# A change to a kernel

A Trainium2 kernel in raw Bass for eight cores. Each change is traced through the code before it is run; then its result is given, and at the end why.

## The inputs

The reference program's inputs, by name, type and shape, before any split over the cores:

~~~text
x: float32 [64, 64, 256]
ctx_2048: float32 [64, 64, 256]
L0_xattn_ln_w: float32 [256]
L0_xattn_ln_b: float32 [256]
L0_xattn_wq: float32 [2048, 256]
L0_xattn_wq_scale: float32 []
L0_xattn_q_in_scale: float32 [256]
L0_xattn_wqx: float32 [2048, 256]
L0_xattn_wqx_scale: float32 []
L0_xattn_qx_in_scale: float32 [256]
L0_xattn_wk: float32 [1024, 256]
L0_xattn_wk_scale: float32 []
L0_xattn_k_in_scale: float32 [256]
L0_xattn_wv: float32 [1024, 256]
L0_xattn_wv_scale: float32 []
L0_xattn_v_in_scale: float32 [256]
L0_xattn_w_kv_x: float32 [2048, 256]
L0_xattn_qln_w: float32 [128]
L0_xattn_qln_b: float32 [128]
L0_xattn_kln_w: float32 [128]
L0_xattn_kln_b: float32 [128]
L0_xattn_qxln_w: float32 [128]
L0_xattn_qxln_b: float32 [128]
L0_xattn_kxln_w: float32 [128]
L0_xattn_kxln_b: float32 [128]
L0_xattn_wproj: float32 [256, 4096]
L0_xattn_proj_w_scale: float32 []
L0_xattn_proj_in_scale: float32 []
L0_xattn_proj_smooth: float32 [4096]
L0_ffn_gate_w: float32 [8, 256]
L0_ffn_w1: float32 [8, 256, 176]
L0_ffn_w3: float32 [8, 256, 176]
L0_ffn_w2: float32 [8, 176, 256]
L0_ffn_sw1: float32 [256, 352]
L0_ffn_sw3: float32 [256, 352]
L0_ffn_sw2: float32 [352, 256]
~~~

## The kernel

This version passes the check below. Parts that the changes do not touch are left out, as marked.

~~~python
from contextlib import ExitStack
import concourse.bass as bass
from concourse import mybir
F32 = mybir.dt.float32
F16 = mybir.dt.float16
BF16 = mybir.dt.bfloat16
U16 = mybir.dt.uint16
ALU = mybir.AluOpType
ACT = mybir.ActivationFunctionType
AX = mybir.AxisListType
P = 128
H = 256
KC = H // P
NH, G = 16, 8
E, I, SI = 8, 176, 352
# ... lines 16 to 19 left out
BLK = 512
# ... lines 21 to 50 left out
def bass_xattn_moe(nc, x, cond, w_blocks, kv_blocks, proj_blocks, w1T, w3T, w2, gateT, vecs, out):
    es = ExitStack()
    with es:
        def sb(name, shape, dt=F32):
            return es.enter_context(nc.sbuf_tensor(name, shape, dt))
        def sem(name):
            return es.enter_context(nc.semaphore(name))
# ... lines 58 to 89 left out
        zln = sb("zln", [P, H])
        zT = sb("zT", [P, KC, P])
        condT = sb("condT", [P, KC, P])
        xs = sb("xs", [P, 4, KC, P], BF16)
        xm = sb("xm", [P, 4, KC, P], BF16)
        xq = sb("xq", [P, 4, KC, P], BF16)
        xp = sb("xp", [P, 4, 2, KC, P], F16)
        raw = sb("raw", [P, 2, 12, P])
        stats = sb("stats", [P, 2, 12, 6])
        st_a = sb("st_a", [P, 12])
        st_b = sb("st_b", [P, 12])
        minus_mean = sb("minus_mean", [P, 2, 12])
        shift = sb("shift", [P, 2, 12])
        rstd = sb("rstd", [P, 2, 12])
        qkT = sb("qkT", [P, 12, P])
        vals = sb("vals", [P, 4, BLK])
        smax = sb("smax", [P, 8])
        shifted = sb("shifted", [P, 8, 64])
        ex = sb("ex", [P, 8, 64])
# ... lines 109 to 115 stand in the diff
        x1 = sb("x1", [P, H])
        x1keep = sb("x1keep", [P, H])
        f_stat = sb("f_stat", [P, 6])
        f_mv = sb("f_mv", [P, 2])
        f_r = sb("f_r", [P, 1])
        xn = sb("xn", [P, H])
        xnT = sb("xnT", [P, 2, KC, P])
        g_col = sb("g_col", [P, 8])
        g_sh = sb("g_sh", [P, E])
        g_ex = sb("g_ex", [P, E])
        g_sc = sb("g_sc", [P, E])
        g_gt = sb("g_gt", [P, E, E])
        g_eq = sb("g_eq", [P, E, E])
        g_rank = sb("g_rank", [P, E])
        g_sel = sb("g_sel", [P, E])
        comb = sb("comb", [P, E])
        rest = sb("rest", [P, E])
        comb3 = sb("comb3", [P, 4, 32], BF16)
        combT = sb("combT", [P, P], BF16)
        combs = sb("combs", [P, 2 * NU, P])
        th = sb("th", [P, DEPTH, 2, P])
# ... lines 137 to 144 stand in the diff
        s_wp = [sem(f"wproj_in{j}") for j in range(4)]
        s_up = sem("wup_in")
        in_abs_ready, abs_turned, peak_spread = sem("in_abs_ready"), sem("abs_turned"), sem("peak_spread")
        const_step = sem("const_step")
        tab_step = sem("tab_step")
        pad_zeroed = sem("pad_zeroed")
        apart = sem("apart")
        x_in, c_in, r_in, out_sent = sem("x_in"), sem("cond_in"), sem("res_in"), sem("out_sent")
        z_transposed, c_transposed = sem("z_transposed"), sem("cond_transposed")
        proj_done, qk_transposed, scores_done = sem("proj_done"), sem("qk_transposed"), sem("scores_done")
        p_transposed, pv_done, o_done = sem("p_transposed"), sem("pv_done"), sem("o_done")
        xn_transposed, gate_done, comb_transposed = sem("xn_transposed"), sem("gate_done"), sem("comb_transposed")
        spread_done, up_done, down_done = sem("spread_done"), sem("up_done"), sem("down_done")
        zT_ready, condT_ready, raw_ready, v_ready = sem("zT_ready"), sem("condT_ready"), sem("raw_ready"), sem("v_ready")
        qkT_ready, exp_done, pT_ready, cat_scaled = sem("qkT_ready"), sem("exp_done"), sem("pT_ready"), sem("cat_scaled")
        xnT_ready, gexp_done, combT_ready = sem("xnT_ready"), sem("gate_exp_done"), sem("combT_ready")
        combs_ready, tanh_done = sem("combs_ready"), sem("tanh_done")
        first_in = sem("first_in")
        ln1_step, xqkv_step, xx_step = sem("ln1_step"), sem("xqkv_step"), sem("xx_step")
# ... lines 164 to 169 left out
        def by(per, t, k):
            return max(0, min(per * t + k, per * TILES))
        def has(t, j=0):
            return 0 <= 4 * t + j < QUADS
        def ffn(t):
            return 0 <= t < TILES
        def in_drain(f):
            return f >= TILES - 2
        def last_tile(f):
            return f == TILES - 1
        def ups(f, j, place):
            if not ffn(f):
                return ()
            return (UP_AT_LAST if last_tile(f) else UP_AT_DRAIN if in_drain(f) else UP_AT).get((j, place), ())
        def gates(f, j, place):
            if not ffn(f):
                return ()
            return (GATE_AT_LAST if last_tile(f) else GATE_AT_DRAIN if in_drain(f) else UP_AT).get((j, place), ())
        def tanhs(f, j, place):
            if not ffn(f):
                return ()
            return (TANH_AT_LAST if last_tile(f) else TANH_AT_DRAIN if in_drain(f) else UP_AT).get((j, place), ())
        def earlier(u):
            return u + DEPTH * ((NU - 1 - u) // DEPTH)
        def downs(f, j, place):
# ... lines 195 to 202 stand in the diff
            banks = (V_BANK, P_BANK[1], P_BANK[0], H_BANK) if last_tile(f) else (H_BANK, *P_BANK) if in_drain(f) else (H_BANK,)
            return bank[banks[u % len(banks)]]
        def run(eng, step):
            for j in (0, 1, 2, 3):
                step(-1, j)
            for t in range(TILES + 2):
                for j in range(4):
                    step(t, j)
        def spread_to(f, q, a, b):
            where = (T_BANK[0], S_BANK, T_BANK[1], T_BANK[0]) if last_tile(f) else (T_BANK[0], Y_BANK, T_BANK[0], T_BANK[0])
            return bank[where[q]][:, P * a:P * b]
        block = es.enter_context(nc.Block())
        @block.sync
        def _(sp):
            sp.dma_start(xin[:, :], x[0:P, :]).then_inc(x_in, 16)
            sp.dma_start(vec[:, :], vecs).then_inc(s_vec, 16)
            def load_kv(h):
                for v in range(2):
                    sp.dma_start(w_kv[:, h, v, :, :], kv_blocks[2 * h + v, :, :].rearrange("p (c n) -> p c n", c=KC))\
# ... lines 222 to 260 left out
        def _(pool):
            done = [0]
            def made(instruction):
                instruction.then_inc(const_step, 1)
                done[0] += 1
                pool.wait_ge(const_step, done[0])
# ... lines 267 to 272 left out
            made(pool.memset(minus_half[:, :], -0.5))
            load_attn(0, 0)
            load_attn(0, 1)
            def identity(m):
                made(pool.memset(m[:, :], 0.0))
                made(pool.affine_select(out=m[:, :], in_=m[:, :], compare_op=ALU.not_equal, fill=1.0, base=0,
                                        pattern=[[-1, P]], channel_multiplier=1))
            identity(ident)
            def expert_band(q):
                rows = expert_rows[32 * q:32 * q + 32, :]
                made(pool.affine_select(out=rows, in_=rows, compare_op=ALU.is_ge, fill=0.0, base=0,
                                        pattern=[[1, 2 * NU * P]], channel_multiplier=-I))
                made(pool.affine_select(out=rows, in_=rows, compare_op=ALU.is_ge, fill=0.0, base=I - 1,
                                        pattern=[[-1, 2 * NU * P]], channel_multiplier=I))
            def setup_later(t, j):
                if (t, j) == (-1, 0):
                    made(pool.memset(eps_head[:, :, :], P * EPS))
                    load_attn(0, 2)
                    load_attn(0, 3)
                if (t, j) == (-1, 1):
                    for blk in range(4):
                        load_attn(1, blk)
                if (t, j) == (-1, 2):
                    load_attn(2, 1)
                    load_attn(2, 2)
# ... lines 298 to 305 stand in the diff
                if (t, j) == (0, 2):
                    load_proj(2)
                    load_proj(3)
                if (t, j) == (0, 3):
                    made(pool.memset(expert_rows[:, :], 1.0))
                    expert_band(0)
                if (t, j) == (1, 0):
                    pool.wait_ge(ln1_pow, by(2, t + 1, 2))
                    identity(ident16)
                    expert_band(1)
                if (t, j) == (1, 1):
                    pool.wait_ge(p_ready, by(4, t, j))
                    expert_band(2)
                if (t, j) == (1, 2):
                    made(pool.memset(tri[:, :, :], 1.0))
                    pool.wait_ge(p_ready, by(4, t, j))
                    made(pool.affine_select(out=tri[:, :, :], in_=tri[:, :, :], compare_op=ALU.is_ge, fill=0.0, base=-1,
                                            pattern=[[1, E], [-1, E]], channel_multiplier=0))
                    made(pool.memset(comb3[:, :, :], 0.0))
                    made(pool.memset(comb3[:, 0, E:NE], 0.5))
# ... lines 326 to 329 left out
            def step(t, j):
# ... lines 331 to 347 left out
                if has(t, j):
# ... lines 349 to 351 left out
                    t2, j2 = back(t, j, 2)
                    pool.wait_ge(xhat_ready, by(4, t2, j2 + 1))
                    pool.wait_ge(xhat_act, by(4, t2, j2 + 1))
# ... lines 355 to 379 left out
                t1, j1 = back(t, j, 1)
                if has(t1, j1):
                    pool.wait_ge(exp_done, by(4, t1, j1 + 1))
                    pool.wait_ge(soft_step, by(16, t1, 4 * j1 + 4))
                    t2, j2 = back(t, j, 2)
                    pool.wait_ge(p_transposed, by(4, t2, j2 + 1))
# ... lines 386 to 403 left out
        def _(act):
            act.wait_ge(const_step, 1)
            act.activation(g_ex[:, :], minus_half[:, 0:E], ACT.Exp)
            act.wait_ge(tab_step, 1)
            def step(t, j):
                b = j % 2
                t1, j1 = back(t, j, 1)
                t2, j2 = back(t, j, 2)
                cross1 = j1 >= 2
                def evac_T(blk):
                    ln = (V_KXLN if cross1 else V_KLN) if blk == 0 else (V_QXLN if cross1 else V_QLN)
                    act.wait_ge(qk_transposed, by(12, t1, 3 * j1 + blk + 1))
                    if blk == 0:
                        act.wait_ge(scores_done, by(4, t2, j2 + 1))
                    tb = T_BANK[blk % 2]
                    act.activation(qkT[:, 4 * blk:4 * blk + 4, :].rearrange("p a b -> p (a b)"), bank[tb][:, :],
                                   ACT.Identity, scale=ln_scale[:, (ln - V_QLN) // 2:(ln - V_QLN) // 2 + 1],
                                   bias=vec[:, ln + 1:ln + 2]).then_inc(qkT_ready, 1)
                def evac_raw(blk):
                    act.wait_ge(proj_done, by(16, t, 4 * j + blk + 1))
                    act.wait_ge(qk_transposed, by(12, t2, 3 * j2 + blk + 1))
                    act.activation(raw[:, b, 4 * blk:4 * blk + 4, :].rearrange("p a b -> p (a b)"),
                                   bank[P_BANK[blk % 2]][:, :], ACT.Copy).then_inc(raw_ready, 1)
                def evac_values():
# ... lines 428 to 434 stand in the diff
                    if q == 0:
                        act.wait_ge(act_ready, by(NU, t - 3, NU))
                    n = min(4, 2 * NU - 4 * q)
                    act.wait_ge(spread_done, by(NB, t - 2, q + 1))
                    act.activation(combs[:, 4 * q:4 * q + n, :].rearrange("p c n -> p (c n)"),
                                   spread_to(t - 2, q, 0, n), ACT.Copy).then_inc(combs_ready, 1)
# ... lines 441 to 452 stand in the diff
                    f = t - 2
                    for u in tanhs(f, j, place):
                        act.wait_ge(up_done, by(NU, f, u + 1))
                        if u >= DEPTH:
                            act.wait_ge(gated, by(14, f, 2 * (u - DEPTH) + 1))
                        else:
                            act.wait_ge(gated, by(14, f - 1, 2 * earlier(u) + 1))
                        act.activation(th[:, u % DEPTH, :, :].rearrange("p c n -> p (c n)"), up_bank(f, u)[:, 0:256], ACT.Tanh,
                                       scale=0.5).then_inc(tanh_done, 1)
                if has(t, j):
                    evac_raw(0)
                if has(t1, j1):
                    evac_T(0)
                if has(t, j):
                    evac_raw(1)
                if has(t1, j1):
                    evac_T(1)
                if has(t, j):
                    evac_raw(2)
                if has(t1, j1):
                    evac_T(2)
                if ffn(t - 2) and not last_tile(t - 2) and j == 1:
                    spread_out(1)
                tanh("early")
                if ffn(t - 1) and j == 3:
                    act.wait_ge(xn_transposed, by(1, t - 1, 1))
                    act.wait_ge(up_done, by(NU, t - 3, NU))
                    act.activation(xnT[:, (t - 1) % 2, :, :].rearrange("p c n -> p (c n)"), bank[T_BANK[0]][:, 0:H],
                                   ACT.Copy).then_inc(xnT_ready, 1)
# ... lines 482 to 491 stand in the diff
                    act.wait_ge(xqkv_step, by(8, t, 1))
                    for c in range(KC):
                        last = act.activation(zT[:, c, :], bank[T_BANK[0]][:, c * P:c * P + P], ACT.Identity,
                                              scale=vec[:, V_LNW + c:V_LNW + c + 1], bias=vec[:, V_LNB + c:V_LNB + c + 1])
                    last.then_inc(zT_ready, 1)
                if has(t) and j == 0:
                    act.wait_ge(c_transposed, by(1, t, 1))
                    act.wait_ge(proj_done, by(16, t - 1, 16))
                    act.activation(condT[:, :, :].rearrange("p c n -> p (c n)"), bank[T_BANK[0]][:, 0:H],
                                   ACT.Copy).then_inc(condT_ready, 1)
                if j == 0:
                    scale_cat(0)
# ... lines 504 to 510 stand in the diff
                    act.activation(ex[:, :, :], shifted[:, :, :], ACT.Exp, scale=SCALE).then_inc(exp_done, 1)
                if j > 0:
                    evac_values()
                if j > 0:
                    scale_cat(0)
                if last_tile(t - 2) and j == 0:
                    spread_out(0)
                    spread_out(1)
                    spread_out(2)
                tanh("mid")
                if ffn(t - 2) and not last_tile(t - 2) and j == 0:
                    spread_out(0)
                if j == 0:
                    evac_values()
                if ffn(t - 1) and j == 3:
                    act.wait_ge(gate_step, by(17, t - 1, 2))
                    act.activation(g_ex[:, :], g_sh[:, :], ACT.Exp).then_inc(gexp_done, 1)
                if ffn(t - 2) and not last_tile(t - 2) and j == 1:
# ... lines 529 to 541 stand in the diff
        def _(dve):
            dve.memset(w_up[:, :, :, FI:256 * NU], 0.0).then_inc(pad_zeroed, 1)
            dve.memset(w_down[96:128, 2 * NU - 1, :], 0.0).then_inc(pad_zeroed, 1)
            in_scales = vec[:, V_IN:V_IN + 8].rearrange("p (a c) -> p a c", c=KC)
            def peaks():
                dve.wait_ge(s_vec, 16)
                dve.tensor_reduce(in_abs[:, :], in_scales, AX.X, ALU.max, apply_absolute_value=True).then_inc(in_abs_ready, 1)
                dve.reciprocal(inv_in[:, :], vec[:, V_IN:V_IN + 8])
                dve.reciprocal(inv_smooth[:, :], vec[:, V_SMOOTH:V_SMOOTH + 32])
                dve.tensor_scalar(ln_scale[:, :], vec[:, V_QLN:V_QLN + 8:2], float(P) ** 0.5, None, ALU.mult)
                dve.tensor_tensor(out_scale[:, :], vec[:, V_PW:V_PW + 1], vec[:, V_PI:V_PI + 1], ALU.mult).then_inc(tab_step, 1)
                dve.wait_ge(abs_turned, 1)
                dve.tensor_reduce(peak_row[:, :], bank[S_BANK][0:4, 0:P], AX.X, ALU.max).then_inc(tab_step, 1)
                dve.wait_ge(tab_step, 2)
                dve.tensor_copy(peak_rows[:, :], peak_row[:, :].broadcast_to([4, P])).then_inc(tab_step, 1)
            def tables():
                dve.wait_ge(peak_spread, 1)
                dve.tensor_scalar(in_peak[:, :], bank[S_BANK][:, P:P + 4], 1e-30, None, ALU.max).then_inc(tab_step, 1)
                dve.wait_ge(tab_step, 4)
# ... lines 561 to 569 left out
                dve.wait_ge(const_step, 4)
# ... lines 571 to 616 left out
            def step(t, j):
                b = j % 2
                t1, j1 = back(t, j, 1)
                t2, j2 = back(t, j, 2)
                t3, j3 = back(t, j, 3)
# ... lines 622 to 625 left out
                if has(t3, j3):
                    t4, j4 = back(t, j, 4)
                    clip, binade, magic, push, pull = quantise(
                        quant_step, t3, cat[:, :, :].rearrange(flat), catm[:, :, :].rearrange(flat),
                        catq[:, :, :].rearrange(flat), 20, 5 * j3,
                        lambda: dve.wait_ge(o_done, by(4, t4, j4 + 1)))
                def head_stats(blk):
# ... lines 633 to 635 left out
                    if blk == 0:
                        dve.wait_ge(rstd_step, by(44, t2, 11 * j2 + 11))
# ... lines 638 to 649 left out
                def finish(f):
# ... lines 651 to 654 left out
                    dve.tensor_tensor(yout[:, :], bank[Y_BANK][:, 0:H], (x1 if last_tile(f) else x1keep)[:, :], ALU.add)\
# ... lines 656 to 661 left out
                sc = bank[S_BANK][:, :].rearrange("p (g t) -> p g t", t=64)
# ... lines 663 to 692 left out
                    whole = "p a b c -> p (a b c)"
                    xclip, xbinade, xmagic, xpush, xpull = quantise(
                        xqkv_step, t + 1, xs[:, 0:3].rearrange(whole), xm[:, 0:3].rearrange(whole),
                        xq[:, 0:3].rearrange(whole), 8, 1, nothing)
                if has(t) and j == 0:
                    xclip, xbinade, xmagic, xpush, xpull = quantise(
                        xx_step, t, xs[:, 3].rearrange(flat), xm[:, 3].rearrange(flat),
                        xq[:, 3].rearrange(flat), 8, 1, nothing)
                    xhi, xlo = split_input(xx_step, t, (TX,))
                yhi = ylo = nothing
                if has(t) and has(t + 1) and j == 3:
                    yhi, ylo = split_input(xqkv_step, t + 1, (TQ, TK, TV))
                due = ffn(t - 2) and j == 0
                def rank_greater():
                    if due:
                        dve.wait_ge(gate_step, by(17, t - 2, 5))
                        dve.tensor_tensor(g_gt[:, :, :], sc_f, sc_e, ALU.is_gt).then_inc(gate_step, 1)
                def rank_equal():
                    if due:
# ... lines 712 to 718 stand in the diff
                    if due:
                        dve.wait_ge(gate_step, by(17, t - 2, 8))
                        dve.tensor_tensor(g_gt[:, :, :], g_gt[:, :, :], g_eq[:, :, :], ALU.add).then_inc(gate_step, 1)
                def rank_sum():
                    if due:
                        dve.wait_ge(gate_step, by(17, t - 2, 9))
                        dve.tensor_reduce(g_rank[:, :], g_gt[:, :, :], AX.X, ALU.add).then_inc(gate_step, 1)
                def select():
                    if due:
                        dve.wait_ge(gate_step, by(17, t - 2, 10))
                        dve.scalar_tensor_tensor(g_sel[:, :], g_rank[:, :], 1.5, g_sc[:, :], ALU.is_lt,
                                                 ALU.mult).then_inc(gate_step, 1)
                def select_sum():
                    if due:
                        dve.wait_ge(gate_step, by(17, t - 2, 11))
                        dve.tensor_reduce(g_col[:, 3:4], g_sel[:, :], AX.X, ALU.add).then_inc(gate_step, 1)
                def select_inverse():
                    if due:
                        dve.wait_ge(gate_step, by(17, t - 2, 12))
# ... lines 738 to 742 left out
                def weights_high():
                    if due:
                        dve.wait_ge(gate_step, by(17, t - 2, 14))
                        dve.wait_ge(comb_transposed, by(1, t - 3, 1))
                        dve.tensor_copy(comb3[:, 0, 0:E], comb[:, :]).then_inc(gate_step, 1)
                def weights_rest():
                    if due:
                        dve.wait_ge(gate_step, by(17, t - 2, 15))
                        dve.tensor_tensor(rest[:, :], comb[:, :], comb3[:, 0, 0:E], ALU.subtract).then_inc(gate_step, 1)
                def weights_middle():
                    if due:
                        dve.wait_ge(gate_step, by(17, t - 2, 16))
                        dve.tensor_copy(comb3[:, 1, 0:E], rest[:, :]).then_inc(gate_step, 1)
                def weights_low():
                    if due:
                        dve.wait_ge(gate_step, by(17, t - 2, 17))
                        dve.tensor_tensor(comb3[:, 2, 0:E], rest[:, :], comb3[:, 1, 0:E], ALU.subtract).then_inc(comb3_ready, 1)
                rank_greater()
                rank_equal()
                if has(t3, j3):
                    dve.wait_ge(cat_scaled, by(8, t3, 2 * j3 + 2))
# ... lines 764 to 796 left out
                if has(t1, j1):
                    dve.wait_ge(scores_done, by(4, t1, j1 + 1))
                    dve.tensor_reduce(smax[:, :], sc, AX.X, ALU.max).then_inc(soft_step, 1)
                weights_middle()
                if has(t1, j1):
                    dve.wait_ge(soft_step, by(16, t1, 4 * j1 + 1))
                    dve.wait_ge(exp_done, by(4, t2, j2 + 1))
# ... lines 804 to 830 left out
                if has(t1, j1):
                    dve.wait_ge(exp_done, by(4, t1, j1 + 1))
                    dve.wait_ge(p_ready, by(4, t2, j2 + 1))
# ... lines 834 to 842 left out
                if has(t1, j1):
                    dve.wait_ge(soft_step, by(16, t1, 4 * j1 + 3))
# ... lines 845 to 867 left out
                if has(t3, j3):
                    dve.wait_ge(o_done, by(4, t3, j3 + 1))
                    if j3 == 0:
                        dve.wait_ge(r_in, by(16, t3, 16))
                    else:
                        dve.wait_ge(o_added, by(4, t3, j3))
                    if j3 == 3:
                        dve.wait_ge(x1_kept, by(1, t3 - 1, 1))
                    dst = x1 if j3 == 3 else xres
                    dve.scalar_tensor_tensor(dst[:, :], bank[S_BANK][:, 0:H], out_scale[:, :], xres[:, :],
# ... lines 878 to 887 left out
        def _(pe):
            pe.wait_ge(const_step, 3)
            def transposes(dst, src, n):
                for i in range(n):
                    last = nc.tensor.transpose(bank[dst][:, i * P:i * P + P], src(i), ident[:, :])
                return last
            pe.wait_ge(in_abs_ready, 1)
            nc.tensor.transpose(bank[S_BANK][0:4, 0:P], in_abs[:, :], ident[:, :]).then_inc(abs_turned, 1)
            pe.wait_ge(tab_step, 3)
            nc.tensor.matmul(bank[S_BANK][:, P:P + 4], peak_rows[:, :], ident[0:4, 0:4], start=True, stop=True)\
              .then_inc(peak_spread, 1)
            def step(t, j):
                b = j % 2
                t1, j1 = back(t, j, 1)
                t2, j2 = back(t, j, 2)
                t3, j3 = back(t, j, 3)
                cross = j >= 2
                def transpose_qk(blk):
                    pe.wait_ge((xhat_ready, xhat_act, xhat_pool)[blk], by(4, t1, j1 + 1))
                    if blk == 0:
                        pe.wait_ge(qkT_ready, by(12, t2, 3 * j2 + 3))
                        if has(t + 1) and j == 3:
                            pe.wait_ge(zT_ready, by(1, t + 1, 1))
                        if ffn(t - 2) and j == 0:
                            pe.wait_ge(xnT_ready, by(1, t - 2, 1))
                        if ffn(t - 2) and j == 1:
                            pe.wait_ge(combs_ready, by(NB, t - 2, 1))
                        if ffn(t - 2) and j == 2:
                            pe.wait_ge(combs_ready, by(NB, t - 2, 3))
                        if ffn(t - 2) and j == 3:
                            pe.wait_ge(combs_ready, by(NB, t - 2, 4))
# ... lines 919 to 925 stand in the diff
                    by_head = tb[:, :].rearrange("p (g b h s) -> p g h b s", g=2, b=2, h=2)
                    for i in range(4):
                        dst = tb[:, i * P:i * P + P] if blk == 0 else by_head[:, i // 2, i % 2]
                        last = nc.tensor.transpose(dst, raw[:, 1 - b, 4 * blk + i, :], ident[:, :])
                    last.then_inc(qk_transposed, 1)
                def project(blk):
                    if blk == 0:
                        pe.wait_ge(raw_ready, by(12, t1, 3 * j1 + 3))
                        if j == 0 and t == 0:
                            pe.wait_ge(first_in, 8)
                        elif j == 0:
                            pe.wait_ge(xqkv_step, by(8, t, 8))
                        if j == 2:
                            pe.wait_ge(condT_ready, by(1, t, 1))
                    elif blk == 1:
                        if (t, j) == (0, 0):
                            pe.wait_ge(first_in, 16)
                        if j == 2:
                            pe.wait_ge(xx_step, by(8, t, 8))
                        pe.wait_ge(v_ready, by(4, t1, j1 + 1))
                    else:
                        pe.wait_ge(raw_ready, by(12, t, 3 * j + blk - 1))
                    if (t, j, blk) == (0, 0, 3):
                        pe.wait_ge(first_in, 24)
                    dst = bank[P_BANK[blk % 2]][:, :]
                    if cross and blk in (0, 3):
                        if t == 0:
                            pe.wait_ge(s_wkv[2 * (j - 2) + blk // 3], 16)
                        for c in range(KC):
                            last = nc.tensor.matmul(dst, condT[:, c, :], w_kv[:, j - 2, blk // 3, c, :],
                                                    start=(c == 0), stop=(c == KC - 1))
                    else:
                        ty = {0: TK, 3: TV}.get(blk, TX if cross else TQ)
                        i = attn_block(j, blk)
                        if t == 0:
                            pe.wait_ge(s_attn[i], 16)
                        for c in range(KC):
                            for part in range(2):
# ... lines 964 to 981 stand in the diff
                    if last_tile(fu):
                        pe.wait_ge(xnT_ready, by(1, fu, 1))
                        if u in (1, 2, 3):
                            pe.wait_ge(gated, by(14, fu - 1, (12, 10, 14)[u - 1]))
                        elif u > 3:
                            pe.wait_ge(gated, by(14, fu, 2 * (u - 3)))
                    elif u == 0:
                        pe.wait_ge(gate_step, by(17, fu, 2))
                    elif in_drain(fu) and u == 1:
                        pe.wait_ge(raw_ready, by(12, TILES - 1, 12))
                    elif in_drain(fu) and u == 2:
                        pe.wait_ge(v_ready, by(4, TILES - 1, 4))
                    else:
                        pe.wait_ge(gated, by(14, fu, 2 * (u - 2 if in_drain(fu) else u)))
                    for w in range(2):
                        for ch in range(2):
                            dst = up_bank(fu, u)[:, 256 * w + P * ch:256 * w + P * ch + P]
                            at = 256 * u + P * ch
                            for c in range(KC):
                                last = nc.tensor.matmul(dst, w_up[:, w, c, at:at + P], xnT[:, fu % 2, c, :],
                                                        start=(c == 0), stop=(c == KC - 1))
                    last.then_inc(up_done, 1)
                def down(fu, u):
                    pe.wait_ge(act_ready, by(NU, fu, u + 1))
                    if u == 0 and last_tile(fu):
                        pe.wait_ge(out_ready, by(1, fu - 1, 1))
                    elif u == 0:
                        pe.wait_ge(combs_ready, by(NB, fu, 2))
                    for ch in range(2):
                        last = nc.tensor.matmul(bank[Y_BANK][:, 0:H], act_ff[:, u % DEPTH, ch, :], w_down[:, 2 * u + ch, :],
                                                start=(u == 0 and ch == 0), stop=(u == NU - 1 and ch == 1))
                    last.then_inc(down_done, 1)
# ... lines 1014 to 1025 stand in the diff
                        pe.wait_ge(combs_ready, by(NB, t - 2, 1))
                        pe.wait_ge(qkT_ready, by(12, t1, 3 * j1 + 3))
                    elif q == 3:
                        pe.wait_ge(combs_ready, by(NB, t - 2, 1 if last_tile(t - 2) else 3))
                        pe.wait_ge(qkT_ready, by(12, t1, 3 * j1 + 3))
                        if has(t + 1):
                            pe.wait_ge(zT_ready, by(1, t + 1, 1))
                    for i in range(4 * q, min(4 * q + 4, 2 * NU)):
                        last = nc.tensor.matmul(spread_to(t - 2, q, i % 4, i % 4 + 1),
                                                expert_rows[:, P * i:P * i + P], combT[:, :], start=True, stop=True)
                    last.then_inc(spread_done, 1)
                def feed(place):
                    for u in ups(t - 2, j, place):
                        up(u)
                    for u in downs(t - 2, j, place):
                        down(t - 2, u)
                if (t, j) == (2, 1):
                    pe.wait_ge(s_wd, 32)
                if (t, j) == (1, 3):
# ... lines 1045 to 1051 stand in the diff
                if has(t1, j1):
                    transpose_qk(0)
                if has(t, j):
                    project(1)
                if has(t1, j1):
                    transpose_qk(1)
                if has(t, j):
                    project(2)
                if has(t1, j1):
                    transpose_qk(2)
                feed("early")
                if ffn(t - 1) and j == 3:
                    pe.wait_ge(ln2_step, by(3, t - 1, 3))
                    pe.wait_ge(combs_ready, by(NB, t - 2, NB))
                    pe.wait_ge(qkT_ready, by(12, t1, 3 * j1 + 3))
                    transposes(T_BANK[0], lambda i: xn[:, i * P:i * P + P], 2).then_inc(xn_transposed, 1)
# ... lines 1068 to 1073 stand in the diff
                    t4, j4 = back(t, j, 4)
# ... lines 1075 to 1083 stand in the diff
                    pe.wait_ge(qkT_ready, by(12, t1, 3 * j1 + 3))
                    transposes(T_BANK[0], lambda i: zln[:, i * P:i * P + P], 2).then_inc(z_transposed, 1)
                if has(t, j):
                    project(3)
                if has(t) and j == 0:
                    pe.wait_ge(c_in, by(16, t, 16))
                    pe.wait_ge(qkT_ready, by(12, t1, 3 * j1 + 3))
# ... lines 1091 to 1097 stand in the diff
                        pe.wait_ge(gated, by(14, t - 2, 14))
                    for c in range(KC):
                        end = nc.tensor.matmul(logits(t - 1), xnT[:, (t - 1) % 2, c, :], w_gate[:, c, :],
                                                start=(c == 0), stop=(c == KC - 1))
                    end.then_inc(gate_done, 1)
                if ffn(t - 2) and j == 3:
                    feed("end")
# ... lines 1105 to 1117 stand in the diff
                        pe.wait_ge(s_wp[j3], 16)
                    pe.wait_ge(soft_step, by(16, t1, 4 * j1 + 2))
                    for i in range(8):
                        last = nc.tensor.matmul(bank[S_BANK][:, 0:H], catq[:, i, :], w_proj[:, 8 * j3 + i, :],
                                                start=(i == 0), stop=(i == 7))
                    last.then_inc(o_done, 1)
                if ffn(t - 2) and j == 0:
                    spread(0)
                    spread(1)
                    if last_tile(t - 2):
                        spread(2)
# ... lines 1129 to 1136 stand in the diff
    import numpy as np
    import concourse.bacc as bacc
    from concourse.bass_utils import run_bass_kernel_spmd
    pre = "L0_xattn_"
    ff = "L0_ffn_"
    a = {k: np.asarray(v) for k, v in a.items()}
    def turned(w):
        return np.ascontiguousarray(w.T)
    def inner(w, s):
        return np.ascontiguousarray(np.concatenate([np.transpose(w, (1, 0, 2)).reshape(H, E * I), s], axis=1))
    def column(v):
        return v.reshape(-1, P).T
    def spread(v):
        return np.broadcast_to(v.reshape(1, 1), (P, 1))
    names = ["q_in_scale", "k_in_scale", "v_in_scale", "qx_in_scale", "ln_w", "ln_b", "qln_w", "qln_b", "kln_w", "kln_b",
             "qxln_w", "qxln_b", "kxln_w", "kxln_b", "proj_smooth"]
    scalars = ["wq_scale", "wk_scale", "wv_scale", "wqx_scale", "proj_w_scale", "proj_in_scale"]
    vecs = np.ascontiguousarray(np.concatenate([column(a[pre + n]) for n in names] + [spread(a[pre + n]) for n in scalars],
                                               axis=1))
# ... lines 1156 to 1183 left out
~~~

## The check

Each version is built for the chip and then run in the instruction-level simulator with its race detector on. The run must end, and the outputs must be finite and agree with the reference within bounds. A version can fail by a data race, a semaphore race, a deadlock, NaN or inf, wrong values, a read of memory that it has not written, or a refusal by the build. The simulator fills memory that was never written with NaN and refuses most reads of bytes that still belong to an earlier tile. The race detector takes semaphore waits and drains, with what follows from them, as order. Queue order serves between TensorE's matmuls and transposes, except in the row-tile case below; on another engine it does not order a compute instruction's write after an earlier compute instruction's read, whatever the distance. It also counts as data races, when nothing orders them, two engines on one PSUM bank and 32-partition quadrant, reads included; two matmuls from different row tiles of one tiling mode into one bank and quadrant; and two Pool instructions in which different Q7 cores both read or both write the same 16 partitions, the cores being counted from each operand's start partition. A wait on an engine's compute instruction covers its earlier compute instructions. Most reads of SBUF or PSUM bytes last written under another tensor's name are refused, padding included.

## Change 1, to the kernel above

~~~diff
--- before.py
+++ after.py
@@ -109,7 +109,7 @@
         rsum = sb("rsum", [P, 8])
         rinv = sb("rinv", [P, 8])
         probs = sb("probs", [P, 4, P])
-        pT = sb("pT", [P, 4, 2, P])
+        pT = sb("pT", [P, 4, P])
         cat = sb("cat", [P, 8, P], BF16)
         catm = sb("catm", [P, 8, P], BF16)
         catq = sb("catq", [P, 8, P], BF16)
@@ -137,8 +137,9 @@
         gu = sb("gu", [P, DEPTH, 2, P])
         act_ff = sb("act_ff", [P, DEPTH, 2, P])
         yout = sb("yout", [P, H])
-        bank = [es.enter_context(nc.psum_tensor(f"bank{i}", [P, 512], F32)) for i in range(8)]
-        P_BANK, T_BANK, S_BANK, V_BANK, H_BANK, Y_BANK = (0, 1), (2, 3), 4, 5, 6, 7
+        banks = es.enter_context(nc.psum_tensor("bank", [P, 8, 512], F32))
+        bank = [banks[:, i, :] for i in range(8)]
+        P_BANK, T_BANK, V_BANK, S_BANK, H_BANK, Y_BANK = (0, 1), (2, 3), 4, 5, 6, 7
         s_vec, s_wd, s_wg = sem("vec_in"), sem("wdown_in"), sem("wgate_in")
         s_attn = [sem(f"wattn_in{i}") for i in range(12)]
         s_wkv = [sem(f"wkv_in{i}") for i in range(4)]
@@ -195,8 +196,9 @@
             if not ffn(f):
                 return ()
             return (DOWN_AT_LAST if last_tile(f) else DOWN_AT_DRAIN if in_drain(f) else DOWN_AT).get((j, place), ())
-        def values_bank(t, half):
-            return bank[Y_BANK if half and t < 2 else V_BANK]
+        VALUE_BANKS = (T_BANK[1], V_BANK)
+        def value_head(lc):
+            return banks[:, T_BANK[1]:V_BANK + 1, 64 * lc:64 * lc + 64]
         def logits(f):
             return bank[S_BANK][:, 0:E] if last_tile(f) else bank[H_BANK][:, 256:256 + E]
         def up_bank(f, u):
@@ -298,8 +300,6 @@
                 if (t, j) == (-1, 3):
                     load_attn(3, 1)
                     load_attn(3, 2)
-                if (t, j) == (0, 0):
-                    made(pool.memset(pT[:, :, :, :], 0.0))
                 if (t, j) == (0, 1):
                     load_proj(0)
                     load_proj(1)
@@ -428,7 +428,7 @@
                     if not has(t, j):
                         return
                     act.wait_ge(proj_done, by(16, t, 4 * j + 4))
-                    act.wait_ge(pv_done, by(8, t - 1, 2 * j + 2))
+                    act.wait_ge(pv_done, by(4, t - 1, j + 1))
                     sc = sigma[:, TV:TV + 1] if j < 2 else 1.0
                     act.activation(vals[:, j, :], bank[P_BANK[1]][:, :], ACT.Copy, scale=sc).then_inc(v_ready, 1)
                 def spread_out(q):
@@ -441,12 +441,12 @@
                 def scale_cat(half):
                     if not has(t2, j2):
                         return
-                    act.wait_ge(pv_done, by(8, t2, 2 * j2 + half + 1))
+                    act.wait_ge(pv_done, by(4, t2, j2 + 1))
                     t3, j3 = back(t, j, 3)
                     act.wait_ge(quant_step, by(20, t3, 5 * j3 + 5))
                     for i in range(4):
                         lc = 4 * half + i
-                        last = act.activation(cat[:, lc, :], values_bank(t, half)[:, i * P:i * P + P], ACT.Copy,
+                        last = act.activation(cat[:, lc, :].rearrange("p (b s) -> p b s", b=2), value_head(lc), ACT.Copy,
                                               scale=inv_smooth[:, 8 * j2 + lc:8 * j2 + lc + 1])
                     last.then_inc(cat_scaled, 1)
                 def tanh(place):
@@ -482,10 +482,8 @@
                 if has(t2, j2):
                     act.wait_ge(p_transposed, by(4, t2, j2 + 1))
                     t3, j3 = back(t, j, 3)
-                    act.wait_ge(pv_done, by(8, t3, 2 * j3 + 2))
-                    tb = bank[T_BANK[1]][:, :].rearrange("p (g n) -> p g n", g=4)
-                    act.activation(pT[0:64, :, 0, :], tb[0:64], ACT.Copy)
-                    act.activation(pT[64:128, :, 1, :], tb[64:128], ACT.Copy).then_inc(pT_ready, 1)
+                    act.wait_ge(pv_done, by(4, t3, j3 + 1))
+                    act.activation(pT[:, :, :].rearrange("p g n -> p (g n)"), bank[T_BANK[1]][:, :], ACT.Copy).then_inc(pT_ready, 1)
                 if has(t + 1) and j == 2:
                     act.wait_ge(z_transposed, by(1, t + 1, 1))
                     act.wait_ge(xx_step, by(8, t, 1))
@@ -504,7 +502,7 @@
                 if ffn(t - 2) and j == 0:
                     act.wait_ge(comb_transposed, by(1, t - 2, 1))
                     act.wait_ge(spread_done, by(NB, t - 3, NB))
-                    act.activation(combT[:, :], bank[T_BANK[1]][:, 0:64].bitcast(BF16), ACT.Copy).then_inc(combT_ready, 1)
+                    act.activation(combT[:, :], bank[T_BANK[0]][:, 0:64].bitcast(BF16), ACT.Copy).then_inc(combT_ready, 1)
                 if has(t1, j1):
                     act.wait_ge(soft_step, by(16, t1, 4 * j1 + 2))
                     act.wait_ge(p_ready, by(4, t2, j2 + 1))
@@ -529,13 +527,13 @@
                     spread_out(2)
                 if ffn(t - 2) and j == (1 if last_tile(t - 2) else 2):
                     spread_out(3)
+                scale_cat(1)
                 if has(t, j):
                     act.wait_ge(rstd_step, by(44, t, 11 * j + 11))
                     for h in range(4, 8):
                         last = act.activation(raw[:, b, h, :], raw[:, b, h, :], ACT.Identity, scale=rstd[:, b, h:h + 1],
                                               bias=shift[:, b, h:h + 1])
                     last.then_inc(xhat_act, 1)
-                scale_cat(1)
                 tanh("late")
             run(act, step)
         @block.vector
@@ -712,7 +710,7 @@
                         dve.tensor_tensor(g_eq[:, :, :], sc_f, sc_e, ALU.is_equal).then_inc(gate_step, 1)
                 def rank_before():
                     if due:
-                        dve.wait_ge(const_step, 18)
+                        dve.wait_ge(const_step, 17)
                         dve.wait_ge(gate_step, by(17, t - 2, 7))
                         dve.tensor_tensor(g_eq[:, :, :], g_eq[:, :, :], tri[:, :, :], ALU.mult).then_inc(gate_step, 1)
                 def rank_ahead():
@@ -919,7 +917,7 @@
                         if has(t) and j == 1:
                             pe.wait_ge(condT_ready, by(1, t, 1))
                     elif blk == 1:
-                        pe.wait_ge(pT_ready, by(4, t3, j3 + 1))
+                        pe.wait_ge(cat_scaled, by(8, t3, 2 * j3 + 2))
                     else:
                         pe.wait_ge(qkT_ready, by(12, t1, 3 * j1 + 1))
                     tb = bank[T_BANK[blk % 2]]
@@ -964,18 +962,15 @@
                                 last = nc.tensor.matmul(dst, xp[:, ty, part, c, :], w_attn[:, i, c, :],
                                                         start=(c == 0 and part == 0), stop=(c == KC - 1 and part == 1))
                     last.then_inc(proj_done, 1)
-                def values(half):
-                    if half == 0:
-                        pe.wait_ge(pT_ready, by(4, t2, j2 + 1))
-                        pe.wait_ge(v_ready, by(4, t2, j2 + 1))
-                        pe.wait_ge(cat_scaled, by(8, t3, 2 * j3 + 2))
-                    else:
-                        pe.wait_ge(cat_scaled, by(8, t2, 2 * j2 + (0 if t < 2 else 1)))
-                    for i in range(2):
-                        g = 2 * half + i
-                        last = nc.tensor.matmul(values_bank(t, half)[:, 256 * i:256 * i + 256], vals[:, j2, g * P:g * P + P],
-                                                pT[:, g, :, :].rearrange("p b (h s) -> p h b s", h=2),
-                                                start=True, stop=True)
+                def values():
+                    pe.wait_ge(pT_ready, by(4, t2, j2 + 1))
+                    pe.wait_ge(v_ready, by(4, t2, j2 + 1))
+                    pe.wait_ge(cat_scaled, by(8, t3, 2 * j3 + 2))
+                    for g in range(4):
+                        for s in range(2):
+                            rows = slice(64 * s, 64 * s + 64)
+                            last = nc.tensor.matmul(bank[VALUE_BANKS[s]][:, P * g:P * g + P], vals[rows, j2, g * P:g * P + P],
+                                                    pT[rows, g, :], start=True, stop=True)
                     last.then_inc(pv_done, 1)
                 def up(u):
                     fu = t - 2
@@ -1014,12 +1009,6 @@
                 def spread(q):
                     if q == 0:
                         pe.wait_ge(combT_ready, by(1, t - 2, 1))
-                        pe.wait_ge(qkT_ready, by(12, t1, 3 * j1 + 3))
-                        pe.wait_ge(xnT_ready, by(1, t - 2, 1))
-                        if has(t):
-                            pe.wait_ge(condT_ready, by(1, t, 1))
-                    elif q == 1 and t == 2:
-                        pe.wait_ge(cat_scaled, by(8, 1, 4))
                     elif q == 1 and not last_tile(t - 2):
                         pe.wait_ge(out_ready, by(1, t - 3, 1))
                     elif q == 2 and not last_tile(t - 2):
@@ -1045,7 +1034,7 @@
                     pe.wait_ge(s_wg, 16)
                 if (t, j) == (2, 0):
                     pe.wait_ge(s_up, 32)
-                    pe.wait_ge(const_step, 18)
+                    pe.wait_ge(const_step, 17)
                     pe.wait_ge(pad_zeroed, 2)
                 if has(t, j):
                     project(0)
@@ -1068,6 +1057,7 @@
                 if has(t2, j2):
                     pe.wait_ge(p_ready, by(4, t2, j2 + 1))
                     pe.wait_ge(qkT_ready, by(12, t1, 3 * j1 + 2))
+                    pe.wait_ge(cat_scaled, by(8, t3, 2 * j3 + 2))
                     transposes(T_BANK[1], lambda i: probs[:, i, :], 4).then_inc(p_transposed, 1)
                 if has(t1, j1):
                     pe.wait_ge(qkT_ready, by(12, t1, 3 * j1 + 3))
@@ -1075,9 +1065,10 @@
                     pe.wait_ge(o_added, by(4, t4, j4 + 1))
                     for g in range(4):
                         for bt in range(2):
-                            last = nc.tensor.matmul(bank[S_BANK][:, P * g + 64 * bt:P * g + 64 * bt + 64],
-                                                    qkT[:, 4 + 2 * g + bt, :],
-                                                    qkT[:, g, 64 * bt:64 * bt + 64], start=True, stop=True)
+                            for h in range(2):
+                                last = nc.tensor.matmul(bank[S_BANK][64 * h:64 * h + 64, P * g + 64 * bt:P * g + 64 * bt + 64],
+                                                        qkT[:, 4 + 2 * g + bt, 64 * h:64 * h + 64],
+                                                        qkT[:, g, 64 * bt:64 * bt + 64], start=True, stop=True)
                     last.then_inc(scores_done, 1)
                 if has(t + 1) and j == 2:
                     pe.wait_ge(ln1_step, by(3, t + 1, 3))
@@ -1091,7 +1082,7 @@
                     transposes(T_BANK[0], lambda i: cin[:, i * P:i * P + P], 2).then_inc(c_transposed, 1)
                 feed("fill")
                 if has(t2, j2):
-                    values(0)
+                    values()
                 if ffn(t - 1) and j == 3:
                     pe.wait_ge(xnT_ready, by(1, t - 1, 1))
                     if not last_tile(t - 1):
@@ -1105,13 +1096,14 @@
                 feed("mid")
                 if ffn(t - 2) and j == 0:
                     pe.wait_ge(comb3_ready, by(1, t - 2, 1))
-                    pe.wait_ge(pT_ready, by(4, t2, j2 + 1))
-                    nc.tensor.transpose(bank[T_BANK[1]][:, 0:64].bitcast(BF16), comb3[:, :, :].rearrange("p a b -> p (a b)"),
+                    pe.wait_ge(qkT_ready, by(12, t1, 3 * j1 + 3))
+                    pe.wait_ge(xnT_ready, by(1, t - 2, 1))
+                    if has(t):
+                        pe.wait_ge(condT_ready, by(1, t, 1))
+                    nc.tensor.transpose(bank[T_BANK[0]][:, 0:64].bitcast(BF16), comb3[:, :, :].rearrange("p a b -> p (a b)"),
                                         ident16[:, :]).then_inc(comb_transposed, 1)
                 if ffn(t - 2) and not last_tile(t - 2) and j == 1:
                     spread(2)
-                if has(t2, j2) and j == 3:
-                    values(1)
                 if has(t3, j3):
                     pe.wait_ge(quant_step, by(20, t3, 5 * j3 + 5))
                     if t3 == 0:
@@ -1129,8 +1121,6 @@
                         down(t - 3, NU - 1)
                 if ffn(t - 2) and j == (1 if last_tile(t - 2) else 2):
                     spread(3)
-                if has(t2, j2) and j != 3:
-                    values(1)
                 feed("late")
             run(pe, step)
 def kernel(**a):
~~~

### Trace

1. Hunks in the diff's order.
- `pT` loses its batch axis: [P,4,2,P] becomes [P,4,P].
- Eight PSUM tensors become one `banks` of [P,8,512] with views; V_BANK is now 4 and S_BANK 5.
- `values_bank` goes; `VALUE_BANKS` = (3,4) and `value_head` appear.
- Pool's zeroing of `pT` goes, and both `const_step` waits drop from 18 to 17.
- `pv_done` counts 4 per tile instead of 8 in three ACT waits.
- `scale_cat` reads two banks, and its second half moves before the `xhat_act` work.
- The `pT` evacuation becomes one copy.
- The comb transpose and `combT` read move from bank 3 to bank 2, and the spread waits move with them.
- `transpose_qk(1)` and the probability transposes wait on `cat_scaled`.
- `values()` does all groups as K=64 matmuls; scores are split by h into M=64 matmuls.

2. PSUM space and names. 8·512·4 bytes is 16384 bytes per partition, exactly eight banks, and each `banks[:, i, :]` starts at 2048·i. `up_bank` assigns its own local `banks`, so it shadows the outer tensor only inside that function; `value_head` still reaches the PSUM tensor. `value_head` takes indices 3:5, so banks 3 and 4, with a free step of one bank. The Trainium skill's page on advanced engine details and errata says that one instruction may read several PSUM banks. Output and input are both [P,2,64].

3. Value layout. Are the columns still right? Scores have partitions (h s) and columns (g, bt, key). After the transpose, partitions are (bt, key) and columns are g, then (h s). For batch 0 the product uses rows 0:64 of `vals` and `pT[rows, g, :]`, landing in bank 3 at 128g. Batch 1 uses rows 64:128 and lands in bank 4. Head lc=2g+h sits at 128g+64h = 64·lc, which is what `value_head(lc)` takes. With lc=7: g=3, h=1, columns 448:512. Then `rearrange("p (b s) -> p b s", b=2)` puts bank 3 into columns 0:64 of `cat` and bank 4 into 64:128. The former zeros only cancelled the other batch; K=64 does not touch it, so the removed memset leaves no unwritten read. The one ACT copy writes all of `pT`, 512 elements on each side.

4. Row tiles. The s=0 matmuls start at partition 0, the s=1 matmuls at 64. Can both write one bank? s=0 writes bank 3 only, s=1 bank 4 only, for every g. Both operands start at the same partition, a multiple of 32. Across steps, bank 3 goes from K=128 transposes to K=64 matmuls, but `pe.wait_ge(pT_ready, by(4, t2, j2 + 1))` lies between. The next K=128 use waits on `cat_scaled`. `pv_done` sits on the last s=1 matmul; the TensorE page has matmuls completing in program order, so it covers the s=0 ones.

5. Scores. Each h takes 64 columns of `qkT[:, 4+2g+bt]` and writes partitions 64h..64h+63. These are the same values in the same places. Both have K=128, so they differ only in column tile, which may share a bank. Each is a complete `start`/`stop` group, so clearing the bits of its two quadrants harms no open sum.

6. `pv_done`. One increment per (t,j) with has(t2,j2): unit (0,0) at t=0, j=2 gives 1, unit (0,3) at t=1, j=1 gives 4, unit (1,0) gives 5. `scale_cat` for unit (1,0) waits by(4,1,1)=5. `evac_values` at (1,0) rewrites `vals[:,0]` after by(4,0,1)=1, the reader of that slot. The `pT` copy waits for unit t3, the previous reader. The last unit gives 4·TILES. The printed waits agree; other lines are left out.

7. `const_step`. The visible calls are minus_half 1, ident 2 and 3, eps_head 4, then expert_rows 5, band 0 6-7, ident16 8-9, band 1 10-11, band 2 12-13, tri 14-15, comb3 16-17. The total is 17, provided the left-out lines add none, and it was 18 with the `pT` memset. Constant 18 therefore matched the same count, and 17 covers the last comb3 memset. The waits for 1, 3 and 4 precede the removed call.

8. Bank 3 reuse. At step n, values of unit n-2 fill bank 3 and ACT reads it twice, ending at 2·(unit)+2. At n+1, `transpose_qk(1)` waits `by(8, t3, 2 * j3 + 2)`, exactly that unit. Then `evac_T(1)` reads, and the probability transposes wait for `3 * j1 + 2` and again `cat_scaled`. The latter matters at (TILES,1), where has(t1,j1) is false and no `transpose_qk(1)` runs. ACT copies `pT`, and `values` waits for it. Bank 3 is never overwritten under a reader. The dropped `pT_ready` wait in `transpose_qk(1)` is implied, because `cat_scaled` follows `pv_done`, which follows `pT_ready`.

9. Bank 4. `values` waits `cat_scaled` of t3, the last reader. The last tile's `up(0)` uses V_BANK at t=TILES+1; it waits `xnT_ready` of that tile, made by ACT at (TILES,3), after the last `scale_cat` at (TILES,1). DVE touches bank 4 only for those ups. Scores and output projection now live in bank 5 under the same S_BANK waits.

10. Bank 2 and the comb transpose, at j=0. Earlier users are `transpose_qk(2)`, the cond transposes and xn of the step before. The added waits name `qkT_ready` by(12,t1,3·j1+3), `xnT_ready` of t-2 and `condT_ready` of t. Spreads of the previous tile were read before, since the xn transposes wait `combs_ready` by(NB, t-2, NB) at their own t. `spread(0)` then overwrites bank 2 after `combT_ready`, which implies all three moved waits. At t=TILES+1 has(t) is false and no cond transpose exists.

11. Bank 7. At t=2 `spread(1)` loses its `cat_scaled` wait and takes by(1,-1,1)=0. Is something still in Y_BANK? Its former user for t<2 was the second half of values, now in banks 3 and 4. The first down comes later and waits for `combs_ready` 2. For the last tile, spread 1 goes to S_BANK as before, and spread 2 goes to bank 3, which is idle since (TILES,1).

12. Cycles. At j=0 ACT runs the T copies, `pT`, cond, `scale_cat(0)`, combT, exp. PE runs transposes, scores, cond transposes, `values`, then the comb transpose, whose new waits are all on ACT work placed earlier. `values` needs `pT_ready`, `v_ready` of t2 and `cat_scaled` of t3, all earlier than `scale_cat(0)` on ACT. `scale_cat(1)` needs the same `pv_done` as half 0 and the `quant_step` count already passed, so moving it before `xhat_act` adds no new dependence. PE at n+1 waits for `cat_scaled` of step n, while ACT before that point awaits only step-n spreads; no cycle closes. The inner parts of DVE are left out, but their unit counts on `cat_scaled` remain 8 per tile.

13. Weighing. No fault was met. The riskiest new access is ACT's read over banks 3 and 4 while PE returns to bank 3; `pe.wait_ge(cat_scaled, by(8, t3, 2 * j3 + 2))` closes it in both places. The row-tile pair is separated by bank. What remains is unseen lines and the builder's treatment of the single PSUM tensor. The forecast is a pass.

Verdict before the run: it passes the check (chance of passing: 85 in 100).

### Result

The version passed the check.

## Why change 1 passed

A near version failed with a data race:

~~~text
PsumBankConflict: PSUM bank conflict (core 0): PE WRITE(bank) and the earlier Activation READ(bank) both use PSUM bank 3, partitions 0-31, and nothing orders them: the earlier instruction is Activation instruction #373 and engine PE is only synchronized with Activation instructions through #367.
Prior Instruction I-1580 : ACT Activation out=[dt.bfloat16@cat_set+896:[[1024, 128], [1, 128]]] in=[dt.float32@bank_set+1984:[[4096, 128], [1024, 2], [1, 64]], 0, dt.float32@inv_smooth_set+23:[[32, 128], [1, 1]], 0] func=ActivationFunctionType.Copy  update:S[cat_scaled]++1
[cut]
~~~

From that version to this one:

~~~diff
--- before.py
+++ after.py
@@ -140,5 +140,5 @@
         banks = es.enter_context(nc.psum_tensor("bank", [P, 8, 512], F32))
         bank = [banks[:, i, :] for i in range(8)]
-        P_BANK, T_BANK, S_BANK, V_BANK, H_BANK, Y_BANK = (0, 1), (2, 3), 4, 5, 6, 7
+        P_BANK, T_BANK, V_BANK, S_BANK, H_BANK, Y_BANK = (0, 1), (2, 3), 4, 5, 6, 7
         s_vec, s_wd, s_wg = sem("vec_in"), sem("wdown_in"), sem("wgate_in")
         s_attn = [sem(f"wattn_in{i}") for i in range(12)]
@@ -199,5 +199,5 @@
         VALUE_BANKS = (T_BANK[1], V_BANK)
         def value_head(lc):
-            return banks[:, T_BANK[1]:V_BANK + 1:V_BANK - T_BANK[1], 64 * lc:64 * lc + 64]
+            return banks[:, T_BANK[1]:V_BANK + 1, 64 * lc:64 * lc + 64]
         def logits(f):
             return bank[S_BANK][:, 0:E] if last_tile(f) else bank[H_BANK][:, 256:256 + E]
@@ -1058,4 +1058,5 @@
                     pe.wait_ge(p_ready, by(4, t2, j2 + 1))
                     pe.wait_ge(qkT_ready, by(12, t1, 3 * j1 + 2))
+                    pe.wait_ge(cat_scaled, by(8, t3, 2 * j3 + 2))
                     transposes(T_BANK[1], lambda i: probs[:, i, :], 4).then_inc(p_transposed, 1)
                 if has(t1, j1):
~~~

The weakest point is bank 3. ACT now reads it in `scale_cat` through `value_head(lc)`, and PE soon refills it with the probability transposes. While `has(t1, j1)` holds, `transpose_qk(1)` waits on `cat_scaled` first. At step (TILES, 1) it does not run, so only `pe.wait_ge(cat_scaled, by(8, t3, 2 * j3 + 2))` before `transposes(T_BANK[1], ...)` orders the two.

The near version lacks that line. Its message names an ACT read at `bank_set+1984` = 3·512 + 448, which is lc = 7 in bank 3, with scale `inv_smooth_set+23` = 8·2 + 7, so j2 = 2. A unit with j2 = 2 is scaled at a step with j = 0, and PE's next write to bank 3 comes at j = 1. There `transpose_qk(1)` carries the wait except at (TILES, 1), so the PE write is the transposes of that step, where (t3, j3) = (TILES-1, 2). The remaining `qkT_ready` wait caps at 12·TILES, which ACT reaches before `scale_cat(0)`, more than six instructions before #373, so #367 must come from another wait. The exponential of the last unit, which its probabilities and so `p_ready` depend on, stands after `scale_cat(0)` and before `scale_cat(1)`. Neither wait covers #373, the last instruction of `scale_cat(1)`. The bank renumbering leaves bank 3 in use in both versions.

The deciding rule, from the check, the message and the Trainium skill's PSUM page, is that two engines on one bank and quadrant need an order, reads included. The old kernel's `scale_cat` did not read bank 3.

The trace in hindsight. The forecast was right. Step 8 decided it: it found that the added wait matters at (TILES,1), the place the near message fits. Step 12 is false where it says "ACT before that point awaits only step-n spreads": before `scale_cat(1)` ACT also waits on `proj_done`, `pv_done`, `soft_step`, `quant_step` and, in `tanh("mid")`, `up_done` and `gated`. The run settles that no cycle closes. Step 7's total of 17 and step 9's claim about DVE on bank 4 lean on left-out lines; the pass shows no fault from either in the simulator. The doubt about one PSUM tensor of eight banks is settled there too. The chip was not run.

To carry over. When a change makes another engine read a PSUM bank that PE reuses, check each later PE write to it in the drain steps, where a guarded block that carried the wait no longer runs.
